# A change to a kernel

A Trainium2 kernel in raw Bass. Each change is traced through the code before it is run; then its result is given, and at the end why.

## The inputs

From the reference program:

~~~python
kernel_name = 'mk_prb_d2_jaxref_r8_d66a27'
~~~

The reference program's inputs, by name, type and shape:

~~~text
L0_attn_x: float32 [4, 1024, 128]
L0_attn_w_qkv: float32 [384, 128]
L0_attn_w_proj: float32 [128, 128]
L0_attn_b_proj: float32 [128]
L0_attn_w_dwc: float32 [128, 3]
L0_attn_b_dwc: float32 [128]
L0_ffn_W_fc: float32 [512, 128]
L0_ffn_W_proj: float32 [128, 512]
L1_attn_norm_scale: float32 [128]
L1_attn_Wq: float32 [128, 128]
L1_attn_Wk: float32 [128, 128]
L1_attn_Wv: float32 [128, 128]
L1_attn_Wo: float32 [128, 128]
L1_ffn_w_gate: float32 [352, 128]
L1_ffn_w_up: float32 [352, 128]
L1_ffn_w_down: float32 [128, 352]
~~~

## The kernel

This version passes the check below. Parts that the changes do not touch are left out, as marked.

~~~python
from contextlib import ExitStack
import numpy as np
import concourse.bass as bass
from concourse import mybir
ALU = mybir.AluOpType
ACT = mybir.ActivationFunctionType
AX_X = mybir.AxisListType.X
F32 = mybir.dt.float32
BF16 = mybir.dt.bfloat16
I32 = mybir.dt.int32
P = 128
B, T, C = 4, 1024, 128
H, D = 16, 8
TT = T // P
CT = 4
NCH = TT // CT
W = CT * P
F0 = 512
FB = F0 // P
# ... lines 20 to 26 stand in the diff
KA = 96
KM = KA + 3
EPS0 = 1e-6
EPS_LN = 1e-5
# ... lines 31 to 40 left out
        for _ in range(5):
# ... lines 42 to 57 left out
def build(nc, x, wqkvT, wp0T, bp0, wdwc, bdwc, wfcT, wpfT, nscale, wq, wk, wv, wo, wgu, wd,
          ident_d, blockones_d, headsel_d, cossin_d, strip_d, out):
    ctx = ExitStack()
    with ctx:
        def sb(name, shape, dt=F32):
            return ctx.enter_context(nc.sbuf_tensor(name, shape, dt))
        def sem(name):
            return ctx.enter_context(nc.semaphore(name))
# ... lines 66 to 77 left out
        nsc = sb("nsc", [P, 1])
        w_q = sb("w_q", [P, C])
        w_k = sb("w_k", [P, C])
        w_v = sb("w_v", [P, C])
# ... lines 82 to 89 stand in the diff
        identb = sb("identb", [P, P], BF16)
        bones = sb("bones", [P, P])
        hsel = sb("hsel", [P, H])
        cossin = sb("cossin", [P, 2, T])
        strip = sb("strip", [P, T])
        half = sb("half", [P, TT])
        x_all = sb("x_all", [P, B * TT, C])
        v_all = sb("v_all", [P, NG, TT, HG * D])
        o_all = sb("o_all", [P, NG, TT, HG * D])
        mean2 = sb("mean2", [P, B * TT])
        rs2 = sb("rs2", [P, B * TT])
        area = sb("area", [P, AREA])
        class Layout:
            def __init__(self):
                self.at = 0
            def __call__(self, shape, dt=F32):
                n = int(np.prod(shape)) * (2 if dt == BF16 else 4) // 4
                flat = area[:, self.at:self.at + n]
                self.at += n
                assert self.at <= AREA, self.at
                if dt != F32:
                    flat = flat.bitcast(dt)
                if len(shape) == 1:
                    return flat
                names = "abcd"[:len(shape)]
                return flat.rearrange(f"p ({' '.join(names)}) -> p {' '.join(names)}",
                                      **dict(zip(names[1:], shape[1:])))
        w1 = Layout()
# ... lines 118 to 137 left out
        relu = w1([FB, W])
        h0 = w1([FB, W])
# ... lines 140 to 146 left out
        xa = w1([TT, C])
        xaT = w1([T])
        rc = w1([2, W])
        rsn = w1([2, W])
# ... lines 151 to 157 stand in the diff
        probs = w2([2, HG, W])
        vg = [w2([TT, HG, 32]) for _ in range(2)]
        mx = w2([2, CT, HG])
        mres = w2([CT, HG])
        mp = w2([2, CT, 3, HG], BF16)
# ... lines 163 to 185 stand in the diff
        PD = ctx.enter_context(nc.psum_tensor("PD", [P, 512], F32))
        weights_in = sem("weights_in")
        wide_in = sem("wide_in")
        setup_v = sem("setup_v")
# ... lines 190 to 194 left out
        pool_chain = sem("pool_chain")
# ... lines 196 to 213 left out
        relu_ready = sem("relu_ready")
        h0_ready = sem("h0_ready")
# ... lines 216 to 236 left out
        stage_in = sem("stage_in")
# ... lines 238 to 243 left out
        mT_ready = sem("mT_ready")
        m_in = sem("m_in")
        scored = sem("scored")
        exp_ready = sem("exp_ready")
# ... lines 248 to 252 left out
        o_ready = sem("o_ready")
# ... lines 254 to 256 left out
        ffn_chain = sem("ffn_chain")
        xq_ready = sem("xq_ready")
        xq_turned = sem("xq_turned")
        xqT_ready = sem("xqT_ready")
        gu_ready = sem("gu_ready")
        silu_ready = sem("silu_ready")
        hb_ready = sem("hb_ready")
        hq_ready = sem("hq_ready")
        h_turned = sem("h_turned")
        hT_ready = sem("hT_ready")
        os_ready = sem("os_ready")
        os_turned = sem("os_turned")
# ... lines 269 to 278 stand in the diff
        step_w = [W - max(0, s * P - c * W) for c, s in STEPS]
        units_of, u, spent = [], 0, 0
        for k in range(NS):
            n0 = u
            while u < len(UNITS) and (k == NS - 1 or
                                      spent + (UNITS[u][0] + 1) * P <= HG * sum(step_w[:k + 1]) + P):
# ... lines 285 to 291 stand in the diff
                eng.sem_inc(held, 1)
        def phase1_over(eng):
            eng.wait_ge(v1_ready, 1 + NCH * B)
            eng.wait_ge(v1_taken, 1 + NCH * B)
            eng.wait_ge(hi_ready, NCH * B)
            eng.wait_ge(parts_ready, 1 + 2 * NCH * B)
            eng.wait_ge(rope_taken, 1 + NCH * B)
            eng.wait_ge(parts_out, 1 + 96 * NCH * B)
        def groups(eng, body):
            body(0, 0, True, False)
            with eng.Fori(0, (NG - 2) // 2) as m:
# ... lines 303 to 314 stand in the diff
                self.eng, self.s, self.base, self.n = eng, s, 0, 0
            def link(self, ins):
                self.n += 1
                ins.then_inc(self.s, 1)
                self.eng.wait_ge(self.s, self.base + self.n)
        @block.sync
        def _(sp):
            for s in from_one:
                sp.sem_inc(s, 1)
            loads = [(w_qkv, wqkvT), (w_p0, wp0T), (dwc, wdwc), (dwb, bdwc), (w_fc, wfcT),
                     (nsc, nscale), (w_q, wq), (w_k, wk), (w_v, wv), (w_o, wo),
                     (ident, ident_d), (bones, blockones_d), (hsel, headsel_d), (strip, strip_d)]
            sp.dma_start(x_all[:, 0:TT, :], x[0].rearrange("(n p) c -> p n c", p=P)).then_inc(x_in, 16)
            for dst, src in loads:
                sp.dma_start(dst[:, :], src).then_inc(weights_in, 16)
# ... lines 330 to 336 stand in the diff
                sp.wait_ge(x_in, 16 * b)
                sp.dma_start(x_all[:, TT * b:TT * (b + 1), :],
                             x[b].rearrange("(n p) c -> p n c", p=P)).then_inc(x_in, 16)
            with sp.Fori(0, B) as b:
                for c in range(NCH):
                    sp.wait_ge(parts_ready, 1 + 2 * (NCH * b + c + 1))
                    for z, scratch in ((0, qparts), (1, kparts)):
                        dst = scratch[bass.ds(b * H, H), :, c * W:(c + 1) * W]
# ... lines 345 to 348 left out
            def load_stack(n, par):
                for dst, src, moves in ((qst[par], qparts, ((0, 0, D), (D, 0, 2 * D), (3 * D, 0, 3 * D))),
                                        (kst[par], kparts, ((0, D, 2 * D), (2 * D, 2 * D, D), (3 * D, 0, 3 * D)))):
                    for row, part, rows in moves:
                        heads = src[bass.ds(n * HG, HG), part:part + rows, :]
                        sp.dma_start(dst[row:row + rows, :, :], heads.rearrange("h r t -> r h t")).then_inc(stage_in, 16)
            def load_m(n, par, c):
                sp.wait_ge(mT_ready, 2 * n + c + 1)
                sp.dma_start(qst[par][KA:KM, :, c * W:(c + 1) * W], mT[0:3 * HG, c, :]).then_inc(m_in, 16)
            sp.wait_ge(p2_const, 1)
            load_stack(0, 0)
            load_m(0, 0, 0)
            def sp_group(n, par, first, final):
                if not final:
                    if not first:
                        sp.wait_ge(scored, HG * NS * n)
                    load_stack(n + 1, 1 - par)
                load_m(n, par, 1)
# ... lines 367 to 377 stand in the diff
            mm = nc.tensor.matmul
            tr = nc.tensor.transpose
            pe.wait_ge(setup_v, 1)
            mm(PD[:, 0:C], dwb_wide[:, :], w_p0[:, :], start=True, stop=True).then_inc(setup_pe, 1)
# ... lines 382 to 388 stand in the diff
            pe.wait_ge(setup_pool, 1)
            with pe.Fori(0, B) as b:
                q = NCH * b
                for c in range(NCH):
# ... lines 393 to 460 left out
                for c in range(NCH):
# ... lines 462 to 475 left out
                    for i in range(CT):
                        t0 = (c * CT + i) * P
                        last = mm(PD[:, i * P:(i + 1) * P], xaT[:, t0:t0 + P], ws_v[:, :], start=True, stop=True)
                    last.then_inc(v1_ready, 1)
            phase1_over(pe)
# ... lines 481 to 489 stand in the diff
                    sw = min(512, w - s0)
# ... lines 491 to 496 stand in the diff
                    last = tr(PD[0:3 * HG, 0:W // 2].bitcast(BF16)[:, i * P:(i + 1) * P],
                              mp[:, c, i].rearrange("p r j -> p (r j)"), identb[:, :])
                last.then_inc(m_turned, 1)
            def probs_v(n, par, k):
                c, s = STEPS[k]
                off = max(0, s * P - c * W)
                pe.wait_ge(exp_ready, HG * (NS * n + k + 1))
# ... lines 504 to 511 left out
                              probs[:, k % 2, j, off:W], start=(s == 0), stop=(s == CT * (c + 1) - 1))
                last.then_inc(pv_done, 1)
            def turn_o(k):
                pe.wait_ge(oc_ready, k + 1)
# ... lines 516 to 609 stand in the diff
            ch = Chain(act, act_chain)
            act.wait_ge(setup_pe, 2)
            act.wait_ge(setup_pool, 1)
            nc.scalar.activation(w_gu[:, 0:6 * P].rearrange("p (a n) -> p a n", a=2), PA[:, 0:2, 0:3 * P], ACT.Copy)
            nc.scalar.activation(w_d[:, 0:2, :], PA[:, 2, 0:2 * P].rearrange("p (a n) -> p a n", a=2), ACT.Copy)
            nc.scalar.activation(w_d[0:96, 2, :], PA[0:96, 2, 2 * P:3 * P], ACT.Copy).then_inc(setup_act, 1)
            with act.Fori(0, B) as b:
                q = NCH * b
                for c in range(NCH):
                    act.wait_ge(xn_turned, 1 + q + c + 1)
                    act.wait_ge(v1_ready, 1 + q)
                    av(xnT[:, c * W:(c + 1) * W], PC[:, :], ACT.Copy).then_inc(xnT_ready, 1)
                    act.wait_ge(qk_taken, 1 + q + c + 1)
                    act.wait_ge(kv_ready, 1 + q)
                    av(v0[:, c * CT:(c + 1) * CT, 0:C], PA[:, :, 2 * C:3 * C], ACT.Copy).then_inc(v0_taken, 1)
                    for f in range(FB):
                        act.wait_ge(fc_ready, 2 * FB * b + FB * c + f + 1)
                        av(relu[:, f, :], PB[:, f % 2, :], ACT.Relu).then_inc(relu_ready, 1)
                        act.wait_ge(relu_ready, 1 + 2 * FB * b + FB * c + f + 1)
                        act.wait_ge(y_ready, 1 + q + c)
                        av(h0[:, f, :], relu[:, f, :], ACT.Square).then_inc(h0_ready, 1)
# ... lines 631 to 641 left out
                for c in range(NCH):
# ... lines 643 to 654 left out
                    av(parts[:, 1, 2, :], qkr[:, 1, :], ACT.Copy).then_inc(hi_ready, 1)
            phase1_over(act)
            def take_m(n, c):
# ... lines 658 to 660 left out
                av(mT[0:3 * HG, c, :], PD[0:3 * HG, 0:W // 2].bitcast(BF16), ACT.Copy).then_inc(mT_ready, 1)
            def take_o(n, c):
                k = 2 * n + c
                act.wait_ge(pv_done, NS * n + (CT if c == 0 else NS))
                if not (isinstance(k, int) and k == 0):
                    act.wait_ge(o_turned, k)
                av(oc[:, :], PC[:, :], ACT.Copy).then_inc(oc_ready, 1)
            take_m(0, 0)
            def act_group(n, par, first, final):
                for k, (c, s) in enumerate(STEPS):
                    off = max(0, s * P - c * W)
                    if not (first and k < 2):
                        act.wait_ge(pv_done, NS * n + k - 1)
# ... lines 674 to 712 stand in the diff
            ch = Chain(pool, pool_chain)
            nc.gpsimd.memset(half[:, :], -0.5)
            nc.gpsimd.memset(v0[:, :, C:C + 1], 1.0)
# ... lines 716 to 719 left out
            pool.wait_ge(setup_v, 3)
            ch.n = 0
            with pool.Fori(0, B) as b:
# ... lines 723 to 731 left out
                for c in range(NCH):
                    pool.wait_ge(sq_ready, q + c + 1)
                    pool.wait_ge(q_turned, 1 + q + c)
                    tt(qk[:, :, :], sq[:, :, :], qk2[:, :, :], ALU.mult).then_inc(cube_ready, 1)
# ... lines 736 to 744 left out
                for c in range(NCH):
# ... lines 746 to 758 left out
                    for z in range(2):
                        last = tt(lo[z], qkr[:, z, :], hm[:, z, :], ALU.subtract).then_inc(parts_ready, 1)
                assert ch.n == G_LINKS, ch.n
            phase1_over(pool)
            for par in range(2):
                nc.gpsimd.memset(vg[par][:, :, :, :], 0.0)
                nc.gpsimd.memset(qst[par][:, :, :], 0.0)
                nc.gpsimd.memset(kst[par][:, :, :], 0.0).then_inc(pool_chain, 1)
            pool.wait_ge(pool_chain, G_LINKS * B + 2)
            for par in range(2):
                last = nc.gpsimd.memset(vg[par][:, :, :, D:D + 1], 1.0)
            last.then_inc(pool_chain, 1)
            pool.wait_ge(pool_chain, G_LINKS * B + 3)
# ... lines 772 to 774 left out
            pool.wait_ge(p2_const, 1)
            def load_v(n, par):
                nc.gpsimd.tensor_copy(vg[par][:, :, :, 0:D],
# ... lines 778 to 783 stand in the diff
                        off = s * P - c * W
                        hold(pool, exp_ready, HG * (NS * n + k + 1))
                        pr = probs[:, k % 2, :, off:off + P]
                        nc.gpsimd.affine_select(out=pr, in_=pr, pattern=[[0, HG], [1, P]], compare_op=ALU.is_ge,
                                                fill=0.0, base=0, channel_multiplier=-1).then_inc(masked, 1)
                    if k == CT and not final:
# ... lines 790 to 804 stand in the diff
        def _(dve):
# ... lines 806 to 813 stand in the diff
                link(v.reciprocal(rscale, scale))
# ... lines 815 to 834 stand in the diff
                src = ws[:, n, :].rearrange("p (h z d) -> p h z d", z=2, d=D // 2)
                dst = ws[:, n + 1, :].rearrange("p (h z d) -> p h z d", z=2, d=D // 2)
                for z in range(2):
# ... lines 838 to 844 left out
            v.tensor_tensor(bias0[:, :], PD[:, 0:C], bp_wide[:, :], ALU.add).then_inc(setup_v, 1)
# ... lines 846 to 952 left out
            def split_m(n, c):
# ... lines 954 to 958 left out
                v.tensor_scalar(mp[:, c, :, 0, :], m, -1.0, None, ALU.mult).then_inc(split_chain, 1)
                dve.wait_ge(split_chain, k + 1)
                v.scalar_tensor_tensor(mres[:, :, :], m, -1.0, mp[:, c, :, 0, :], ALU.mult, ALU.subtract).then_inc(split_chain, 1)
# ... lines 962 to 964 left out
                v.tensor_tensor(mp[:, c, :, 2, :], mres[:, :, :], mp[:, c, :, 1, :], ALU.subtract).then_inc(m_split, 1)
            def norm_o(n, c):
                k = 2 * n + c
                dve.wait_ge(o_turned, k + 1)
                po = PD[:, :].rearrange("p (i j e) -> p i j e", i=CT, j=HG)
                v.reciprocal(ro[:, :, :], po[:, :, :, D]).then_inc(ro_ready, 1)
                dve.wait_ge(ro_ready, k + 1)
# ... lines 972 to 1032 stand in the diff
    a = {k: np.asarray(v) for k, v in inputs.items()}
    f = np.float32
    gu = np.zeros((6 * P, C), f)
    gu[0:I1] = a["L1_ffn_w_gate"]
    gu[I1:2 * I1] = a["L1_ffn_w_up"]
    ident = np.eye(P, dtype=f)
# ... lines 1039 to 1047 left out
    data = [
        a["L0_attn_x"], a["L0_attn_w_qkv"].T, a["L0_attn_w_proj"].T, a["L0_attn_b_proj"][None, :],
        a["L0_attn_w_dwc"], a["L0_attn_b_dwc"][:, None], a["L0_ffn_W_fc"].T, a["L0_ffn_W_proj"].T,
        a["L1_attn_norm_scale"][:, None], a["L1_attn_Wq"], a["L1_attn_Wk"], a["L1_attn_Wv"], a["L1_attn_Wo"],
        gu, a["L1_ffn_w_down"], ident, blockones, headsel, cossin, strip,
    ]
# ... lines 1054 to 1062 left out
~~~

## The check

Each version is built for the chip and then run in the instruction-level simulator with its race detector on. The run must end, and the outputs must be finite and agree with the reference within bounds. A version can fail by a data race, a semaphore race, a deadlock, NaN or inf, wrong values, a read of memory that it has not written, or a refusal by the build. The simulator fills memory that was never written with NaN and refuses most reads of bytes that still belong to an earlier tile.

## Change 1, to the kernel above

~~~diff
--- before.py
+++ after.py
@@ -20,7 +20,12 @@
 I1 = 352
 I1P = 384
 IB = I1P // P
+IH = I1 // 2
 BLK = 16
+FT = 2
+XB = FT * C // BLK
+HB = FT * I1 // BLK
+NBW = 6 * P // BLK + I1 // BLK
 HG = 4
 G = H // HG
 NG = B * G
@@ -82,8 +87,8 @@
         w_o = sb("w_o", [P, C])
         ws = sb("ws", [P, 4, C])
         ws_v = sb("ws_v", [P, C])
-        wblk = sb("wblk", [P, 70, BLK])
-        wblkq = sb("wblkq", [P, 70, BLK])
+        wblk = sb("wblk", [P, NBW, BLK])
+        wblkq = sb("wblkq", [P, NBW, BLK])
         w_gu = sb("w_gu", [P, 6 * P])
         w_d = sb("w_d", [P, IB, C])
         ident = sb("ident", [P, P])
@@ -151,7 +156,6 @@
         qkr = w1([2, W])
         hm = w1([2, W])
         parts = w1([2, 3, W], BF16)
-        p1_area = w1.at
         w2 = Layout()
         qst = [w2([HG, T], BF16) for _ in range(2)]
         kst = [w2([HG, T], BF16) for _ in range(2)]
@@ -163,23 +167,25 @@
         mT = w2([2, W], BF16)
         oc = w2([W])
         ro = w2([CT, HG])
-        w3 = Layout()
-        w3.at = w2.at
-        xf = w3([CT, C])
-        xq = w3([CT, C])
-        fy = w3([CT, I1P])
-        fe = w3([CT, I1P])
-        xqT = w3([W])
-        sg = w3([2, I1])
-        hb = w3([CT, I1])
-        hq = w3([CT, I1P])
-        hT = w3([2, IB, P])
-        oS = w3([CT, G, HG * D])
-        oT = w3([W])
-        xo = w3([CT, C])
-        fa = w3([CT * I1 // BLK])
-        fs = w3([CT * I1 // BLK])
-        fr = w3([CT * I1 // BLK])
+        xf = w2([FT, C])
+        xq = w2([FT, C])
+        fy = w2([FT * C])
+        fe = w2([FT * C])
+        xqT = w2([FT * P])
+        gub = w2([2, FT, I1])
+        sg = w2([FT, I1])
+        hb = w2([FT, I1])
+        hy = w2([FT * I1])
+        he = w2([FT * I1])
+        hq = w2([FT, I1P])
+        hT = w2([FT, IB, P])
+        fax, fsx, frx = w2([XB]), w2([XB]), w2([XB])
+        fah, fsh, frh = w2([HB]), w2([HB]), w2([HB])
+        oS = [w2([CT, G, HG * D]) for _ in range(2)]
+        oT = [w2([W]) for _ in range(2)]
+        xo = [w2([CT, C]) for _ in range(2)]
+        def blocks(flat, nb):
+            return flat.rearrange("p (k e) -> p k e", k=nb)
         PA = ctx.enter_context(nc.psum_tensor("PA", [P, 4, 512], F32))
         PB = ctx.enter_context(nc.psum_tensor("PB", [P, 2, 512], F32))
         PC = ctx.enter_context(nc.psum_tensor("PC", [P, 512], F32))
@@ -269,10 +275,16 @@
         oT_ready = sem("oT_ready")
         down_ready = sem("down_ready")
         xo_ready = sem("xo_ready")
-        out_done = sem("out_done")
+        gu_taken = sem("gu_taken")
+        x2_ready = sem("x2_ready")
+        xr_ready = sem("xr_ready")
+        hr_ready = sem("hr_ready")
+        out_done = [sem("out_done_even"), sem("out_done_odd")]
         p3_const = sem("p3_const")
+        V_LINKS, G_LINKS = 30, 4
         NK = B * NCH
-        FFN_LINKS = 17
+        FFN_LINKS = 13
+        POOL_LINKS = G_LINKS * B + 3
         STEPS = [(c, s) for c in range(NCH) for s in range(CT * (c + 1))]
         NS = len(STEPS)
         UNITS = [(tb, j) for tb in range(TT) for j in range(HG)]
@@ -285,7 +297,8 @@
                 spent += (UNITS[u][0] + 1) * P
                 u += 1
             units_of.append(range(n0, u))
-        M1_STEP, O1_STEP, O0_STEP, M0_STEP = 1, 2, 6, 7
+        M1_STEP, O1_STEP, O0_STEP, M0_STEP, H_STEP = 1, 2, 6, 7, 10
+        HV_STEP, HQ_STEP, XV_STEP, XQ_STEP = 8, 9, 9, 10
         def hold(eng, s, value):
             eng.wait_ge(s, value)
             if not isinstance(value, int):
@@ -303,12 +316,10 @@
                 body(2 * m + 1, 1, False, False)
                 body(2 * m + 2, 0, False, False)
             body(NG - 1, 1, False, True)
-        V_LINKS, G_LINKS = 30, 4
         from_one = [v1_taken, xaT_ready, qT0_ready, qk_taken, v0_taken, rope_taken, cnt_ready, x1_ready,
                     v1_ready, kv_ready, y_ready, cube_ready, num_ready, proj_ready, parts_out, q_turned,
                     k5_ready, rope_added, xn_turned, ao_turned, xa_turned, ao_ready, aoT_ready, parts_ready,
-                    relu_ready, h0_ready, oT_ready, hb_ready, xo_ready, hT_ready, down_ready, os_turned,
-                    hq_ready, xq_ready, xq_turned, h_turned, out_done]
+                    relu_ready, h0_ready, oT_ready, xo_ready, os_turned, out_done[0], out_done[1]]
         block = ctx.enter_context(nc.Block())
         class Chain:
             def __init__(self, eng, s):
@@ -330,7 +341,7 @@
             sp.dma_start(w_pf[:, :, :], wpfT.rearrange("(b p) c -> p b c", p=P)).then_inc(weights_in, 16)
             sp.dma_start(wblk[:, 0:48, :].rearrange("p (b k) e -> p b (k e)", b=6),
                          wgu.rearrange("(b p) k -> p b k", p=P)).then_inc(weights_in, 16)
-            sp.dma_start(wblk[:, 48:70, :].rearrange("p k e -> p (k e)"), wd).then_inc(weights_in, 16)
+            sp.dma_start(wblk[:, 48:NBW, :].rearrange("p k e -> p (k e)"), wd).then_inc(weights_in, 16)
             sp.dma_start(cossin[:, :, :], cossin_d).then_inc(weights_in, 16)
             sp.dma_start(bp_wide[:, :], bp0.broadcast_to([P, C])).then_inc(weights_in, 16)
             for b in range(1, B):
@@ -367,11 +378,14 @@
                 if not final:
                     load_m(n + 1, 1 - par, 0)
             groups(sp, sp_group)
-            with sp.Fori(0, NK) as k:
-                sp.wait_ge(xo_ready, 1 + k + 1)
-                sp.dma_start(out.rearrange("b (k i p) c -> p (b k) i c", p=P, i=CT)[:, bass.ds(k, 1), :, :],
-                             xo[:, :, :]).then_inc(out_done, 16)
-            sp.wait_ge(out_done, 1 + 16 * NK)
+            with sp.Fori(0, NK // 2) as h:
+                for z in range(2):
+                    k = 2 * h + z
+                    sp.wait_ge(xo_ready, 1 + k + 1)
+                    sp.dma_start(out.rearrange("b (k i p) c -> p (b k) i c", p=P, i=CT)[:, bass.ds(k, 1), :, :],
+                                 xo[z][:, :, :]).then_inc(out_done[z], 16)
+            for z in range(2):
+                sp.wait_ge(out_done[z], 1 + 8 * NK)
         N_WEIGHTS = 16 * 19
         @block.tensor
         def _(pe):
@@ -382,7 +396,7 @@
             pe.wait_ge(setup_v, 2)
             for n in range(9):
                 last = tr(PA[:, n // 3, (n % 3) * P:(n % 3 + 1) * P] if n < 8 else PA[0:96, 2, 2 * P:3 * P],
-                          wblkq[:, 8 * n:min(8 * n + 8, 70), :].rearrange("p k e -> p (k e)"), ident[:, :])
+                          wblkq[:, 8 * n:min(8 * n + 8, NBW), :].rearrange("p k e -> p (k e)"), ident[:, :])
             last.then_inc(setup_pe, 1)
             pe.wait_ge(setup_v, 3)
             pe.wait_ge(setup_act, 1)
@@ -481,9 +495,7 @@
             def score_max(n, par, u):
                 tb, j = UNITS[u]
                 done = 32 * n + u
-                if isinstance(done, int) and done < 2:
-                    pass
-                else:
+                if not (isinstance(done, int) and done < 2):
                     pe.wait_ge(max_taken, done - 1)
                 w = (tb + 1) * P
                 for s0 in range(0, w, 512):
@@ -491,6 +503,14 @@
                     last = mm(PA[:, 2 * (u % 2) + s0 // 512, 0:sw], qst[par][0:KA, j, tb * P:(tb + 1) * P],
                               kst[par][0:KA, j, s0:s0 + sw], start=True, stop=True)
                 last.then_inc(max_scored, 1)
+            def score(n, par, k, j):
+                c, s = STEPS[k]
+                off = max(0, s * P - c * W)
+                e = HG * (NS * n + k) + j
+                if not (isinstance(e, int) and e < 2):
+                    pe.wait_ge(exp_ready, e - 1)
+                mm(PB[:, j % 2, off:W], kst[par][0:KM, j, s * P:(s + 1) * P],
+                   qst[par][0:KM, j, c * W + off:(c + 1) * W], start=True, stop=True).then_inc(scored, 1)
             def turn_m(n, c):
                 pe.wait_ge(m_split, 2 * n + c + 1)
                 for i in range(CT):
@@ -516,94 +536,106 @@
                 for i in range(CT):
                     last = tr(PD[:, i * P:(i + 1) * P], oc[:, i * P:(i + 1) * P], ident[:, :])
                 last.then_inc(o_turned, 1)
+            def turn_xq(n):
+                pe.wait_ge(xq_ready, n + 1)
+                for i in range(FT):
+                    last = tr(PD[:, i * P:(i + 1) * P], xq[:, i, :], ident[:, :])
+                last.then_inc(xq_turned, 1)
+            def gate_up(n, u):
+                i, z = u // 2, u % 2
+                for g in range(2):
+                    last = mm(PD[:, g * IH:(g + 1) * IH], xqT[:, i * P:(i + 1) * P],
+                              w_gu[:, g * I1 + z * IH:g * I1 + (z + 1) * IH], start=True, stop=True)
+                last.then_inc(gu_ready, 1)
+            def turn_h(n, i):
+                pe.wait_ge(hq_ready, n + 1)
+                for m in range(IB):
+                    last = tr(PD[:, m * P:(m + 1) * P], hq[:, i, m * P:(m + 1) * P], ident[:, :])
+                last.then_inc(h_turned, 1)
+            def down(n):
+                pe.wait_ge(hT_ready, FT * (n + 1))
+                for i in range(FT):
+                    for m in range(IB):
+                        last = mm(PD[:, i * P:(i + 1) * P], hT[:, i, m, :], w_d[:, m, :],
+                                  start=(m == 0), stop=(m == IB - 1))
+                last.then_inc(down_ready, 1)
             pe.wait_ge(stage_in, 96)
             for u in range(len(UNITS)):
                 score_max(0, 0, u)
                 if u == 19:
                     turn_m(0, 0)
             def pe_group(n, par, first, final):
-                if not final:
-                    nxt = n + 1
                 for k, (c, s) in enumerate(STEPS):
                     if s == 0:
                         pe.wait_ge(m_in, 16 * (2 * n + c + 1))
-                    off = max(0, s * P - c * W)
+                    if not final and k == 0:
+                        pe.wait_ge(stage_in, 96 * (n + 2))
+                    units = () if final else units_of[k]
                     for j in range(HG):
-                        e = HG * (NS * n + k) + j
-                        if not (isinstance(e, int) and e < 2):
-                            pe.wait_ge(exp_ready, e - 1)
-                        mm(PB[:, j % 2, off:W], kst[par][0:KM, j, s * P:(s + 1) * P],
-                           qst[par][0:KM, j, c * W + off:(c + 1) * W], start=True, stop=True).then_inc(scored, 1)
-                    if not final:
-                        if k == 0:
-                            pe.wait_ge(stage_in, 96 * (n + 2))
-                        for u in units_of[k]:
-                            score_max(nxt, 1 - par, u)
+                        score(n, par, k, j)
+                        for u in units[len(units) * j // HG:len(units) * (j + 1) // HG]:
+                            score_max(n + 1, 1 - par, u)
+                    if k == 0:
+                        if not first:
+                            down(n - 1)
+                            pe.wait_ge(x2_ready, n)
+                        turn_xq(n)
+                    if k == M1_STEP:
+                        pe.wait_ge(xqT_ready, n + 1)
+                        turn_m(n, 1)
+                    if k == O1_STEP:
+                        pe.wait_ge(mT_ready, 2 * n + 2)
+                        if not first:
+                            turn_o(2 * n - 1)
+                            pe.wait_ge(o_ready, 2 * n)
+                    if O1_STEP <= k < O1_STEP + 4:
+                        u = k - O1_STEP
+                        if u > 0:
+                            pe.wait_ge(gu_taken, 4 * n + u)
+                        gate_up(n, u)
+                    if k == O0_STEP:
+                        pe.wait_ge(gu_taken, 4 * n + 4)
+                        turn_o(2 * n)
+                    if k == M0_STEP and not final:
+                        pe.wait_ge(o_ready, 2 * n + 1)
+                        turn_m(n + 1, 0)
+                    if k == H_STEP:
+                        if final:
+                            pe.wait_ge(o_ready, 2 * n + 1)
+                        else:
+                            pe.wait_ge(mT_ready, 2 * n + 3)
+                        turn_h(n, 0)
+                    if k == H_STEP + 1:
+                        pe.wait_ge(hT_ready, FT * n + 1)
+                        turn_h(n, 1)
                     if k > 0:
                         probs_v(n, par, k - 1)
                     elif not first:
                         probs_v(n - 1, 1 - par, NS - 1)
-                    if k == M1_STEP:
-                        if not first:
-                            pe.wait_ge(o_ready, 2 * n - 1)
-                        turn_m(n, 1)
-                    if k == O1_STEP and not first:
-                        pe.wait_ge(mT_ready, 2 * n + 2)
-                        turn_o(2 * n - 1)
-                    if k == O0_STEP:
-                        pe.wait_ge(mT_ready, 2 * n + 2)
-                        if not first:
-                            pe.wait_ge(o_ready, 2 * n)
-                        turn_o(2 * n)
-                    if k == M0_STEP and not final:
-                        pe.wait_ge(o_ready, 2 * n + 1)
-                        turn_m(n + 1, 0)
                 if final:
                     probs_v(n, par, NS - 1)
-                    pe.wait_ge(o_ready, 2 * n + 1)
+                    down(n)
+                    pe.wait_ge(x2_ready, n + 1)
                     turn_o(2 * n + 1)
             groups(pe, pe_group)
-            def down(k, i):
-                pe.wait_ge(hT_ready, 1 + CT * k + i + 1)
-                for m in range(IB):
-                    mm(PD[:, i * P:(i + 1) * P], hT[:, i % 2, m, :], w_d[:, m, :], start=(m == 0), stop=False)
-                mm(PD[:, i * P:(i + 1) * P], oT[:, i * P:(i + 1) * P], w_o[:, :],
-                   start=False, stop=True).then_inc(down_ready, 1)
             pe.wait_ge(o_ready, NCH * NG)
-            pe.wait_ge(p3_const, 1)
-            with pe.Fori(0, NK) as k:
-                pe.wait_ge(xq_ready, 1 + k + 1)
-                pe.wait_ge(oT_ready, 1 + k)
-                for i in range(CT):
-                    last = tr(PC[:, i * P:(i + 1) * P], xq[:, i, :], ident[:, :])
-                last.then_inc(xq_turned, 1)
-                pe.wait_ge(xqT_ready, k + 1)
-                for i in range(CT):
-                    if i < 2:
-                        pe.wait_ge(hb_ready, 1 + CT * k)
-                    else:
-                        pe.wait_ge(hb_ready, 1 + CT * k + i - 1)
-                    mm(PA[:, 2 * (i % 2), 0:I1], xqT[:, i * P:(i + 1) * P], w_gu[:, 0:I1], start=True, stop=True)
-                    mm(PA[:, 2 * (i % 2) + 1, 0:I1], xqT[:, i * P:(i + 1) * P], w_gu[:, I1:2 * I1],
-                       start=True, stop=True).then_inc(gu_ready, 1)
-                pe.wait_ge(os_ready, k + 1)
-                for i in range(CT):
-                    last = tr(PC[:, i * P:(i + 1) * P], oS[:, i, :, :].rearrange("p g e -> p (g e)"), ident[:, :])
-                last.then_inc(os_turned, 1)
-                pe.wait_ge(oT_ready, 1 + k + 1)
-                pe.wait_ge(hq_ready, 1 + k + 1)
-                pe.wait_ge(xo_ready, 1 + k)
-                for i in range(CT):
-                    if i < 2:
-                        pe.wait_ge(hT_ready, 1 + CT * k)
-                    else:
-                        pe.wait_ge(hT_ready, 1 + CT * k + i - 1)
-                    for m in range(IB):
-                        last = tr(PB[:, i % 2, m * P:(m + 1) * P], hq[:, i, m * P:(m + 1) * P], ident[:, :])
-                    last.then_inc(h_turned, 1)
-                    if i > 0:
-                        down(k, i - 1)
-                down(k, CT - 1)
+            with pe.Fori(0, NK // 2) as h:
+                for z in range(2):
+                    k = 2 * h + z
+                    pe.wait_ge(os_ready, k + 1)
+                    pe.wait_ge(oT_ready, 1 + 2 * h)
+                    for i in range(CT):
+                        last = tr(PB[:, z, i * P:(i + 1) * P], oS[z][:, i, :, :].rearrange("p g e -> p (g e)"),
+                                  ident[:, :])
+                    last.then_inc(os_turned, 1)
+                for z in range(2):
+                    k = 2 * h + z
+                    pe.wait_ge(oT_ready, 1 + k + 1)
+                    pe.wait_ge(xo_ready, 1 + 2 * h)
+                    for i in range(CT):
+                        last = mm(PA[:, z, i * P:(i + 1) * P], oT[z][:, i * P:(i + 1) * P], w_o[:, :],
+                                  start=True, stop=True)
+                    last.then_inc(down_ready, 1)
         @block.scalar
         def _(act):
             av = nc.scalar.activation
@@ -674,39 +706,43 @@
                     for j in range(HG):
                         act.wait_ge(scored, HG * (NS * n + k) + j + 1)
                         av(probs[:, k % 2, j, off:W], PB[:, j % 2, off:W], ACT.Exp).then_inc(exp_ready, 1)
-                    if k == 0 and not first:
-                        take_o(n - 1, 1)
+                    if k == 0:
+                        act.wait_ge(xq_turned, n + 1)
+                        av(xqT[:, :], PD[:, 0:FT * P], ACT.Copy).then_inc(xqT_ready, 1)
+                        if not first:
+                            take_o(n - 1, 1)
                     if k == CT:
                         take_o(n, 0)
                     if k == M1_STEP:
                         take_m(n, 1)
+                    if O1_STEP <= k < O1_STEP + 4:
+                        u = k - O1_STEP
+                        act.wait_ge(gu_ready, 4 * n + u + 1)
+                        if u == 0 and not first:
+                            act.wait_ge(hb_ready, n)
+                        av(gub[:, :, u // 2, (u % 2) * IH:(u % 2 + 1) * IH],
+                           PD[:, 0:2 * IH].rearrange("p (g e) -> p g e", g=2), ACT.Copy).then_inc(gu_taken, 1)
+                    if k == O1_STEP + 4:
+                        act.wait_ge(gu_taken, 4 * n + 4)
+                        av(sg[:, :, :], gub[:, 0, :, :], ACT.Silu).then_inc(silu_ready, 1)
                     if k == M0_STEP and not final:
                         take_m(n + 1, 0)
+                    if k >= H_STEP:
+                        i = k - H_STEP
+                        act.wait_ge(h_turned, FT * n + i + 1)
+                        if not first:
+                            act.wait_ge(down_ready, n)
+                        av(hT[:, i, :, :], PD[:, 0:I1P].rearrange("p (m n) -> p m n", m=IB),
+                           ACT.Copy).then_inc(hT_ready, 1)
                 if final:
                     take_o(n, 1)
             groups(act, act_group)
-            act.wait_ge(o_ready, NCH * NG)
-            with act.Fori(0, NK) as k:
-                act.wait_ge(xq_turned, 1 + k + 1)
-                av(xqT[:, :], PC[:, :], ACT.Copy).then_inc(xqT_ready, 1)
-                for i in range(CT):
-                    act.wait_ge(gu_ready, CT * k + i + 1)
-                    if i < 2:
-                        act.wait_ge(hb_ready, 1 + CT * k)
-                    else:
-                        act.wait_ge(hb_ready, 1 + CT * k + i - 1)
-                    av(sg[:, i % 2, :], PA[:, 2 * (i % 2), 0:I1], ACT.Silu).then_inc(silu_ready, 1)
-                act.wait_ge(os_turned, 1 + k + 1)
-                act.wait_ge(down_ready, 1 + CT * k)
-                av(oT[:, :], PC[:, :], ACT.Copy).then_inc(oT_ready, 1)
-                for i in range(CT):
-                    act.wait_ge(h_turned, 1 + CT * k + i + 1)
-                    if i < 2:
-                        act.wait_ge(down_ready, 1 + CT * k)
-                    else:
-                        act.wait_ge(down_ready, 1 + CT * k + i - 1)
-                    av(hT[:, i % 2, :, :], PB[:, i % 2, 0:I1P].rearrange("p (m n) -> p m n", m=IB),
-                       ACT.Copy).then_inc(hT_ready, 1)
+            with act.Fori(0, NK // 2) as h:
+                for z in range(2):
+                    k = 2 * h + z
+                    act.wait_ge(os_turned, 1 + k + 1)
+                    act.wait_ge(down_ready, NG + 2 * h)
+                    av(oT[z][:, :], PB[:, z, :], ACT.Copy).then_inc(oT_ready, 1)
         @block.gpsimd
         def _(pool):
             tt = nc.gpsimd.tensor_tensor
@@ -778,6 +814,28 @@
                                       v_all[:, bass.ds(n, 1), :, :].rearrange("p o b (j d) -> p (o b) j d", d=D)
                                       ).then_inc(vg_ready, 1)
             load_v(0, 0)
+            nc.gpsimd.memset(hq[:, :, I1:I1P], 0.0).then_inc(p3_const, 1)
+            def fp4_end(y, e, dst, scale):
+                nc.gpsimd.tensor_tensor(y, y, e, ALU.subtract).then_inc(pool_chain, 1)
+                return lambda: nc.gpsimd.tensor_tensor(dst, y, scale, ALU.mult)
+            def end_x(n):
+                pool.wait_ge(xr_ready, n + 1)
+                last = fp4_end(blocks(fy, XB), blocks(fe, XB), xq.rearrange("p i (k e) -> p (i k) e", e=BLK),
+                               fsx[:, :].unsqueeze(2).to_broadcast([P, XB, BLK]))
+                pool.wait_ge(pool_chain, POOL_LINKS + 2 * n + 1)
+                if not (isinstance(n, int) and n == 0):
+                    pool.wait_ge(xq_turned, n)
+                last().then_inc(xq_ready, 1)
+            def end_h(n):
+                pool.wait_ge(hr_ready, n + 1)
+                last = fp4_end(blocks(hy, HB), blocks(he, HB),
+                               hq[:, :, 0:I1].rearrange("p i (k e) -> p i k e", e=BLK),
+                               fsh[:, :].rearrange("p (i k) -> p i k", i=FT).unsqueeze(3)
+                               .to_broadcast([P, FT, HB // FT, BLK]))
+                pool.wait_ge(pool_chain, POOL_LINKS + 2 * n + 2)
+                if not (isinstance(n, int) and n == 0):
+                    pool.wait_ge(h_turned, FT * n)
+                last().then_inc(hq_ready, 1)
             def pool_group(n, par, first, final):
                 for k, (c, s) in enumerate(STEPS):
                     if s >= CT * c:
@@ -790,15 +848,24 @@
                         if not first:
                             pool.wait_ge(pv_done, NS * n)
                         load_v(n + 1, 1 - par)
+                    if k == O1_STEP + 5:
+                        pool.wait_ge(silu_ready, n + 1)
+                        if not first:
+                            pool.wait_ge(hr_ready, n)
+                        nc.gpsimd.tensor_tensor(hb[:, :, :], sg[:, :, :], gub[:, 1, :, :],
+                                                ALU.mult).then_inc(hb_ready, 1)
+                    if k == HQ_STEP:
+                        end_h(n)
+                    if k == XQ_STEP and not final:
+                        end_x(n + 1)
+            end_x(0)
             groups(pool, pool_group)
-            nc.gpsimd.memset(hq[:, :, I1:I1P], 0.0).then_inc(p3_const, 1)
             pool.wait_ge(o_ready, NCH * NG)
-            with pool.Fori(0, NK // NCH) as b:
-                for c in range(NCH):
-                    k = NCH * b + c
-                    pool.wait_ge(os_turned, 1 + k)
+            with pool.Fori(0, NK // 2) as b:
+                for c in range(NCH):
+                    pool.wait_ge(os_turned, 1 + 2 * b)
                     for g in range(G):
-                        last = nc.gpsimd.tensor_copy(oS[:, :, g, :], o_all[:, bass.ds(G * b + g, 1),
+                        last = nc.gpsimd.tensor_copy(oS[c][:, :, g, :], o_all[:, bass.ds(G * b + g, 1),
                                                      c * CT:(c + 1) * CT, :].rearrange("p o i e -> p (o i) e"))
                     last.then_inc(os_ready, 1)
         @block.vector
@@ -806,8 +873,7 @@
             v = nc.vector
             ch = Chain(dve, dve_chain)
             link = ch.link
-            def fp4(src, dst, dims, amax, scale, rscale, y, e, link):
-                nb = int(np.prod(dims))
+            def fp4_start(src, nb, amax, scale, rscale, y, e, link):
                 bc = lambda a: a.unsqueeze(2).to_broadcast([P, nb, BLK])
                 link(v.tensor_reduce(amax, src, AX_X, ALU.max, apply_absolute_value=True))
                 link(v.tensor_scalar(scale, amax, 1.0 / 6.0, 1e-12, ALU.mult, ALU.max))
@@ -815,20 +881,18 @@
                 link(v.scalar_tensor_tensor(y, src, SHRINK, bc(rscale), ALU.mult, ALU.mult))
                 link(v.tensor_scalar(e.bitcast(I32), y.bitcast(I32), EXPONENT, None, ALU.bitwise_and))
                 link(v.tensor_scalar(e, e, 1.0, ROUND, ALU.max, ALU.mult))
-                link(v.tensor_tensor(y, y, e, ALU.add))
-                link(v.tensor_tensor(y, y, e, ALU.subtract))
-                if len(dims) == 1:
-                    return v.tensor_tensor(dst, y, bc(scale), ALU.mult)
-                two = lambda a: a.rearrange("p (i k) e -> p i k e", i=dims[0])
-                return v.tensor_tensor(dst, two(y), two(bc(scale)), ALU.mult)
+                return v.tensor_tensor(y, y, e, ALU.add)
             dve.wait_ge(weights_in, N_WEIGHTS)
             v.memset(dwb_wide[:, :], 0.0)
             link(v.tensor_copy(identb[:, :], ident[:, :]))
             v.tensor_scalar(dwb_wide[:, :], dwb_wide[:, :], dwb[:, 0:1], None, ALU.add).then_inc(setup_v, 1)
-            fp4(wblk[:, :, :], wblkq[:, :, :], [70], relu[:, 0, 0:70], relu[:, 0, 128:198], relu[:, 0, 256:326],
-                h0[:, :, :].rearrange("p f w -> p (f w)")[:, 0:70 * BLK].rearrange("p (k e) -> p k e", e=BLK),
-                relu[:, :, :].rearrange("p f w -> p (f w)")[:, 512:512 + 70 * BLK].rearrange("p (k e) -> p k e", e=BLK),
-                link).then_inc(setup_v, 1)
+            yw = h0.rearrange("p f w -> p (f w)")[:, 0:NBW * BLK].rearrange("p (k e) -> p k e", e=BLK)
+            ew = relu.rearrange("p f w -> p (f w)")[:, W:W + NBW * BLK].rearrange("p (k e) -> p k e", e=BLK)
+            link(fp4_start(wblk[:, :, :], NBW, relu[:, 0, 0:NBW], relu[:, 0, P:P + NBW],
+                           relu[:, 0, 2 * P:2 * P + NBW], yw, ew, link))
+            link(v.tensor_tensor(yw, yw, ew, ALU.subtract))
+            v.tensor_tensor(wblkq[:, :, :], yw, relu[:, 0, P:P + NBW].unsqueeze(2).to_broadcast([P, NBW, BLK]),
+                            ALU.mult).then_inc(setup_v, 1)
             link(v.tensor_scalar(ws[:, 0, :], w_q[:, :], nsc[:, 0:1], D ** -0.5, ALU.mult, ALU.mult))
             link(v.tensor_scalar(ws[:, 2, :], w_k[:, :], nsc[:, 0:1], None, ALU.mult))
             for n in (0, 2):
@@ -972,61 +1036,65 @@
                 v.tensor_tensor(o_all[:, bass.ds(n, 1), c * CT:(c + 1) * CT, :]
                                 .rearrange("p o i (j d) -> p (o i) j d", d=D), po[:, :, :, 0:D],
                                 ro[:, :, :].unsqueeze(3).to_broadcast([P, CT, HG, D]), ALU.mult).then_inc(o_ready, 1)
+            fch = Chain(dve, ffn_chain)
+            def fp4_x(n):
+                fch.base, fch.n = FFN_LINKS * n, 0
+                tiles = x_all[:, bass.ds(FT * n, FT), :]
+                if not (isinstance(n, int) and n == 0):
+                    dve.wait_ge(xq_ready, n)
+                for i in range(FT):
+                    last = v.tensor_scalar(xf[:, i, :], x_all[:, bass.ds(FT * n + i, 1), :].rearrange("p o c -> p (o c)"),
+                                           mean2[:, bass.ds(FT * n + i, 1)], rs2[:, bass.ds(FT * n + i, 1)],
+                                           ALU.subtract, ALU.mult)
+                fch.link(last)
+                fp4_start(xf.rearrange("p i (k e) -> p (i k) e", e=BLK), XB, fax[:, :], fsx[:, :], frx[:, :],
+                          blocks(fy, XB), blocks(fe, XB), fch.link).then_inc(xr_ready, 1)
+            def fp4_h(n):
+                fch.base, fch.n = FFN_LINKS * n, XL
+                dve.wait_ge(hb_ready, n + 1)
+                if not (isinstance(n, int) and n == 0):
+                    dve.wait_ge(hq_ready, n)
+                fp4_start(blocks(hb.rearrange("p i c -> p (i c)"), HB), HB, fah[:, :], fsh[:, :], frh[:, :],
+                          blocks(hy, HB), blocks(he, HB), fch.link).then_inc(hr_ready, 1)
+                assert fch.n == FFN_LINKS, fch.n
+            fp4_x(0)
+            XL = fch.n
             for u in range(len(UNITS)):
                 row_max(0, u)
                 if u in (15, 31):
                     split_m(0, u // 16)
+            def add_ffn(n):
+                dve.wait_ge(down_ready, n + 1)
+                tiles = x_all[:, bass.ds(FT * n, FT), :]
+                v.tensor_tensor(tiles, PD[:, 0:FT * P].rearrange("p (i c) -> p i c", i=FT), tiles,
+                                ALU.add).then_inc(x2_ready, 1)
             def dve_group(n, par, first, final):
                 for k in range(NS):
                     for u in (() if final else units_of[k]):
                         row_max(n + 1, u)
                         if u in (15, 31):
                             split_m(n + 1, u // 16)
+                    if k == 0 and not first:
+                        add_ffn(n - 1)
                     if k == O1_STEP and not first:
                         norm_o(n - 1, 1)
                     if k == O0_STEP:
                         norm_o(n, 0)
+                    if k == HV_STEP:
+                        fp4_h(n)
+                    if k == XV_STEP and not final:
+                        fp4_x(n + 1)
                 if final:
+                    add_ffn(n)
                     norm_o(n, 1)
             groups(dve, dve_group)
-            dve.wait_ge(p3_const, 1)
-            fch = Chain(dve, ffn_chain)
-            with dve.Fori(0, NK) as k:
-                fch.base, fch.n = FFN_LINKS * k, 0
-                dve.wait_ge(xq_ready, 1 + k)
-                for i in range(CT):
-                    last = v.tensor_scalar(xf[:, i, :], x_all[:, bass.ds(CT * k + i, 1), :].rearrange("p o c -> p (o c)"),
-                                           mean2[:, bass.ds(CT * k + i, 1)], rs2[:, bass.ds(CT * k + i, 1)],
-                                           ALU.subtract, ALU.mult)
-                fch.link(last)
-                dve.wait_ge(xq_turned, 1 + k)
-                nb = CT * C // BLK
-                blocks = lambda a, n: a.rearrange("p (k e) -> p k e", e=BLK)
-                flat = lambda a: a.rearrange("p i c -> p (i c)")
-                ybuf, ebuf = flat(fy[:, :, :]), flat(fe[:, :, :])
-                fp4(flat(xf[:, :, :]).rearrange("p (k e) -> p k e", e=BLK),
-                    flat(xq[:, :, :]).rearrange("p (k e) -> p k e", e=BLK), [nb], fa[:, 0:nb], fs[:, 0:nb], fr[:, 0:nb],
-                    ybuf[:, 0:nb * BLK].rearrange("p (k e) -> p k e", e=BLK),
-                    ebuf[:, 0:nb * BLK].rearrange("p (k e) -> p k e", e=BLK), fch.link).then_inc(xq_ready, 1)
-                dve.wait_ge(hq_ready, 1 + k)
-                for i in range(CT):
-                    dve.wait_ge(silu_ready, CT * k + i + 1)
-                    v.tensor_tensor(hb[:, i, :], PA[:, 2 * (i % 2) + 1, 0:I1], sg[:, i % 2, :],
-                                    ALU.mult).then_inc(hb_ready, 1)
-                dve.wait_ge(hb_ready, 1 + CT * (k + 1))
-                dve.wait_ge(xq_ready, 1 + k + 1)
-                dve.wait_ge(h_turned, 1 + CT * k)
-                nb = CT * I1 // BLK
-                fp4(flat(hb[:, :, :]).rearrange("p (k e) -> p k e", e=BLK),
-                    hq[:, :, 0:I1].rearrange("p i (k e) -> p i k e", e=BLK), [CT, I1 // BLK],
-                    fa[:, 0:nb], fs[:, 0:nb], fr[:, 0:nb],
-                    ybuf[:, 0:nb * BLK].rearrange("p (k e) -> p k e", e=BLK),
-                    ebuf[:, 0:nb * BLK].rearrange("p (k e) -> p k e", e=BLK), fch.link).then_inc(hq_ready, 1)
-                dve.wait_ge(down_ready, 1 + CT * (k + 1))
-                dve.wait_ge(out_done, 1 + 16 * k)
-                v.tensor_tensor(xo[:, :, :], PD[:, :].rearrange("p (i c) -> p i c", i=CT),
-                                x_all[:, bass.ds(CT * k, CT), :], ALU.add).then_inc(xo_ready, 1)
-            assert fch.n == FFN_LINKS, fch.n
+            with dve.Fori(0, NK // 2) as h:
+                for z in range(2):
+                    k = 2 * h + z
+                    dve.wait_ge(down_ready, NG + k + 1)
+                    dve.wait_ge(out_done[z], 1 + 16 * h)
+                    v.tensor_tensor(xo[z][:, :, :], PA[:, z, :].rearrange("p (i c) -> p i c", i=CT),
+                                    x_all[:, bass.ds(CT * k, CT), :], ALU.add).then_inc(xo_ready, 1)
 def kernel(**inputs):
     import concourse.bacc as bacc
     from concourse.bass_utils import run_bass_kernel_spmd
~~~

### Trace

1. Diff in order.
 - Constants: IH=176, FT=2, XB=16, HB=44, NBW=70. `wblk`/`wblkq` are sized by NBW.
 - Layout: `w3` is folded into `w2`. `gub`, `hy`, `he` and separate x and h scale tiles are added; `oS`, `oT`, `xo` are doubled.
 - Semaphores: `gu_taken`, `x2_ready`, `xr_ready`, `hr_ready` and two `out_done`. FFN_LINKS=13, POOL_LINKS=19. Several names leave `from_one`.
 - SP: the output loop uses two `xo` buffers.
 - PE: `turn_xq`, `gate_up`, `turn_h`, `down` share PD inside the 16 groups; the tail uses PB and PA.
 - ACT: copies `xqT`, `gub`, `hT`, and does Silu.
 - Pool: `fp4_end`, `end_x`, `end_h`, `hb`, an earlier `hq` memset.
 - DVE: `fp4_start`, `fp4_x`, `fp4_h`, `add_ffn`, a new tail.

2. Space. In words, the old w3 held 10,824: 512+512+1536+1536+512+704+1408+1536+768+3·512+264. The new tiles hold 1024+256+1408+704+704+1408+768+768+48+132+3072 = 10,292. The area shrinks, so `assert self.at <= AREA` is no closer.

3. Do the chain counts match? `fp4_x` links once after normalising and six times in `fp4_start`, so XL=7. `fp4_h` starts at 7 and adds six, giving 13=FFN_LINKS. Run order x(0) 1–7, h(0) 8–13, x(1) 14–20 agrees with `base = FFN_LINKS * n`. For Pool, 16 links, two memsets and one more give 19; `end_x(0)` waits 20, `end_h(0)` 21, `end_x(1)` 22, `end_h(15)` 51. The setup chain still has eight links.

4. Is PD overwritten before it is read? In group 0, turn_m(0,0) is followed by turn_xq(0). PE first waits `m_in` 16, and SP's `load_m` waited `mT_ready` 1, so ACT has read PD.
 - Middle group n=5: down(4) waits `hT_ready` 10; `x2_ready` 5 precedes turn_xq(5); `xqT_ready` 6 precedes turn_m(5,1); `mT_ready` 12 precedes turn_o(9); `o_ready` 10 precedes gate_up.
 - Each later gate_up waits `gu_taken` 20+u; turn_o(10) waits `gu_taken` 24; turn_m(6,0) waits `o_ready` 11; turn_h(5,0) waits `mT_ready` 13; turn_h(5,1) waits `hT_ready` 11.
 - Group 15 replaces the mT wait by `o_ready` 31, then runs down(15), `x2_ready` 16, turn_o(31).
 Every handover has a reader's increment. The Trainium skill's PSUM page makes two engines in one bank and quadrant a collision; these waits keep them apart.

5. PD accumulation: `down` finishes tile i=0 before `start=(m == 0)` of i=1 clears the bank's bits, and data stays. gate_up's two matmuls each overwrite 176 disjoint columns, 352 in all.

6. Deadlock at steps 6–11? gate_up u=3 at k=5 needs `gu_taken` 4n+3, given at ACT's k=4 after take_o, which needs probs_v(3) from PE's k=4. Silu at k=6 feeds Pool's `hb` at k=7, DVE's fp4_h at k=8, Pool's end_h at k=9, PE's turn_h at k=10. PE's k=11 score_max may stall on `max_taken` until fp4_h ends, but fp4_h needs only Pool's k=7. Pool's k=9 mask needs exp k=9, which follows. end_x(n+1) at k=10 needs DVE's k=9. No cycle.

7. The moved `stage_in` wait, 96(n+2), now precedes step 0 scores. SP's load_stack(n+1) waits `scored` 48n, all from group n−1. It can be met.

8. Reuse of tiles. `xq` rewrite waits `xq_turned` n; `hq` waits `h_turned` 2n; `gub` and `sg` wait `hb_ready` n; `hb` waits `hr_ready` n; `hT` waits `down_ready` n; `fy`/`fe` wait `xq_ready` n; `hy`/`he` wait `hq_ready` n. `p3_const` has no waiter now; the pad memset precedes end_h on Pool, and each Q7 core finishes its share of one instruction before starting the next, so `hq_ready`, raised when all cores are done, covers it.

9. Tail. `down_ready` enters at 16; the waits are NG+k+1 and NG+2h. `out_done[z]` goes 1, 17, 33, 49, 65, and SP waits 1+64. `oS` waits `os_turned` 1+2b, PB waits `oT_ready` 1+2h, PA waits `xo_ready` 1+2h. `x_all` tiles are updated by `add_ffn` before norm_o(15,1), which gates the tail through `o_ready` 32.

10. First writes of `xf` at fp4_x(0): these bytes alias phase 1. Whether DVE calls `phase1_over` lies in left-out lines, so nothing is concluded.

11. Operand shapes of the new Pool instructions. end_x: `blocks(fy, XB)` is [128,16,16], `xq` as `(i k) e` is [128,16,16], the scale [128,16,16]. All equal.
 end_h passes `blocks(hy, HB)` = [128,44,16] as y. The dst is `hq[:, :, 0:I1].rearrange("p i (k e) -> p i k e")` = [128,2,22,16], since the 384 pitch keeps i apart. The scale is `.to_broadcast([P, FT, HB // FT, BLK])` = [128,2,22,16].
 The subtract on y and e is consistent. The last call, `nc.gpsimd.tensor_tensor(dst, y, scale, ALU.mult)`, then mixes a three-dimensional in0 with a four-dimensional out and in1.

12. Does any line reconcile them? The removed code did: `two = lambda a: a.rearrange("p i k e" ...)` was applied as `two(y), two(bc(scale))`. In the new code only the scale is split; `fp4_end` has no such view for y. Element counts agree (704 each) and order agrees, so a builder that matched counts alone would get right values. The Trainium skill does not say whether operand shapes must match dimension by dimension. The other printed engine instructions equalise shapes, as in `"p o c -> p (o c)"` for `xf`, and explicit `unsqueeze(3)` in norm_o.

13. Weighing. Semaphores, PD handovers and buffer reuse close. The one open defect is end_h's final multiply, with [128,44,16] against [128,2,22,16]. It is met while the kernel is traced, before any run, so it ranks first. Forecast: the build most likely refuses this operand mismatch; if counts suffice, the version should pass, its riskiest access being PD, closed by the waits of step 4.

Verdict before the run: the build refuses it (chance of passing: 42 in 100).

### Result

The version passed the check.

## Why change 1 passed

A near version read memory that it had not written, or went out of bounds:

~~~text
RuntimeError: Attempt to read data for sbuf tensor area (id: 39) accessed memory that's uninitialized
~~~

From that version to this one:

~~~diff
--- before.py
+++ after.py
@@ -382,5 +382,5 @@
                 for z in range(2):
                     k = 2 * h + z
-                    sp.wait_ge(xo_ready, k + 1)
+                    sp.wait_ge(xo_ready, 1 + k + 1)
                     sp.dma_start(out.rearrange("b (k i p) c -> p (b k) i c", p=P, i=CT)[:, bass.ds(k, 1), :, :],
                                  xo[z][:, :, :]).then_inc(out_done[z], 16)
~~~

The output store could most easily break on its first trip. `xo_ready` still stands in `from_one`, so `sp.sem_inc(s, 1)` sets it to 1 before any result exists. DVE raises it once for each `xo[z]` it fills, so it reads k+2 after store k's data is written. `sp.wait_ge(xo_ready, 1 + k + 1)` asks for exactly that: 2 at k=0, 3 at k=1, 9 at k=7.

The near version asks only for `k + 1`. At k=0 that is 1, which the starting increment already meets, so SP may issue the store of `xo[0]` as soon as its phase-2 work is issued. Every later store may also run one fill early, before its own `xo[z]` is written. The message names `area`, the tensor that `Layout` cuts `xo` from. It does not name the tile or the instruction; the read is likely the first store, of `xo[0]`. The rule, that a wait must count the starting increment, comes from the code; the refusal comes from the message.

The return path is also closed: `dve.wait_ge(out_done[z], 1 + 16 * h)` holds each refill until the earlier store from that buffer has counted. In the groups, each change of hands in PD has a reader's increment, such as `x2_ready` before `turn_xq` and `gu_taken` before the next `gate_up`.

On a chip. No chip run of this version is shown, and a pass in the simulator leaves that open.

The trace in hindsight. Step 13 and the verdict went wrong. Steps 11 and 12 found a real difference, `blocks(hy, HB)` at [128,44,16] beside a destination and scale at [128,2,22,16]; step 13 then ranked it as "The build most likely refuses this operand mismatch". It was assumed that operands must agree dimension by dimension. Step 12 had already counted 704 elements in the same order on each side and found no rule. The SBUF page describes each operand as a start address with its own step and count pairs, which gave no ground for a refusal. The passing version keeps this mixed shape, so it is no fault here.

Step 9 recounted `out_done`, `oS`, PB and PA, but never quoted `sp.wait_ge(xo_ready, 1 + k + 1)`, the wait on which the near version fails. `from_one` lists `xo_ready`, so the 1 was there to count. The space sum, link counts and PD handovers in steps 2 to 5 recount correctly, except that the eight links which step 3 gives to the setup chain are those of the weight quantisation alone: the same chain also links the `identb` copy and the `ws` scalings.

To carry over. When a store loop is rewritten for two buffers, add each semaphore's starting increment to its wait and check the first trip. Equal element counts in differently split operand views are not by themselves grounds to forecast a build refusal.
